# A change to a kernel

A Trainium2 kernel in raw Bass. Each change is traced through the code before it is run; then its result is given, and at the end why.

## The inputs

From the reference program:

~~~python
kernel_name = 'mk_metaformer_d2_conv_nchw96_d6ddd1'
~~~

The reference program's inputs, by name, type and shape:

~~~text
x: float32 [32, 96, 56, 56]
L0_conv_w_exp: float32 [576, 96]
L0_conv_g1: float32 [576]
L0_conv_b1: float32 [576]
L0_conv_m1: float32 [576]
L0_conv_v1: float32 [576]
L0_conv_w_dw: float32 [576, 1, 3, 3]
L0_conv_g2: float32 [576]
L0_conv_b2: float32 [576]
L0_conv_m2: float32 [576]
L0_conv_v2: float32 [576]
L0_conv_w_se1: float32 [24, 576]
L0_conv_b_se1: float32 [24]
L0_conv_w_se2: float32 [576, 24]
L0_conv_b_se2: float32 [576]
L0_conv_w_proj: float32 [96, 576]
L0_conv_g3: float32 [96]
L0_conv_b3: float32 [96]
L0_conv_m3: float32 [96]
L0_conv_v3: float32 [96]
L0_ffn_W1: float32 [384, 96]
L0_ffn_b1: float32 [384]
L0_ffn_W2: float32 [96, 384]
L0_ffn_b2: float32 [96]
L1_conv_w1: float32 [96, 96]
L1_conv_b1: float32 [96]
L1_conv_w21: float32 [96, 96]
L1_conv_b21: float32 [96]
L1_conv_w22: float32 [96, 96]
L1_conv_b22: float32 [96]
L1_conv_w3: float32 [96, 96]
L1_conv_b3: float32 [96]
L1_conv_gn1_w: float32 [96]
L1_conv_gn1_b: float32 [96]
L1_conv_gn2_w: float32 [96]
L1_conv_gn2_b: float32 [96]
L1_ffn_W1: float32 [384, 96]
L1_ffn_b1: float32 [384]
L1_ffn_W2: float32 [96, 384]
L1_ffn_b2: float32 [96]
~~~

## The kernel

This version passes the check below. Parts that the changes do not touch are left out, as marked.

~~~python
import concourse.bass as bass
from concourse import mybir
fp32, fp16, fp8, i32 = mybir.dt.float32, mybir.dt.float16, mybir.dt.float8e5, mybir.dt.int32
ALU = mybir.AluOpType
ACT = mybir.ActivationFunctionType
NIMG, C, HH, WW = 32, 96, 56, 56
NPOS = HH * WW
ROWS = 7
NT = HH // ROWS
TW = ROWS * WW
MID, SEH = 576, 24
NCH = MID // 128
CW = MID - NCH * 128
NCK = NCH + 1
NDV = NCH - 1
AHEAD = 2
PH = 4
UNITS, SLOTS = 3, 4
NGR = (MID - NDV * 128) // 32
PW = WW + 2
TAPS = 9
HALF = HH // 2
NTH = HALF // ROWS
QH = HALF // PH
EROWS = QH + 1
XROWS = PH * (2 * QH + 1)
HID, NHC = 4 * C, 4 * C // 128
GP = WW + 1
GLEN = (HH + 2) * GP + 2
SW = ROWS * GP
VR, VW = 32, NPOS // 32
VT = VR // NT
QUAD = 32
SEEDS, ITERS = 3, 3
NEWT = 3 * ITERS
RSQRT_SEED = float(0x5F3759DF - ITERS * (1 << 23) - (1 << 31))
EPS_BN, EPS_LNC, EPS_LNT, EPS_GN = 1e-3, 1e-6, 1e-5, 1e-5
EPS_B = (EPS_LNT, EPS_LNC, EPS_LNT)
RING = 3
NQ = C // 32
PERIOD = 10000
TIMES = {
    "SP": {
# ... lines 44 to 48 left out
        "fetch 1": (23421, 23468, 23500, 23694, 23795, 23804, 23816, 24004),
        "shift": (24280, 24537, 24766, 24807, 24939, 25277, 25313, 25954), "rstd 2": (28475,),
        "fetch 2": (29254, 29708, 30046, 30181, 30549, 30641, 30643, 30686),
        "store": (31436, 31483, 31621, 31905, 32012, 32030, 32068, 32260)},
    "PE": {
# ... lines 54 to 67 left out
        "var 1": (21940, 21985, 22137, 22201, 22281, 22542, 22696, 22738),
        "conv1": (23201, 23376, 23548, 23813, 24017, 24064, 24368, 24646), "gn 0": (25190,),
        "combo": (25552, 25585, 25836, 26019, 26230, 26289, 26408, 26488),
        "fold": (25616, 25620, 25947, 26278, 26288, 26458, 26498, 27128), "gn 1": (27314,), "gn_weights": (27522,),
        "conv3": (27625, 27737, 27780, 27809, 27869, 27937, 27967, 28014),
        "center 2": (27946, 27989, 27996, 28109, 28112, 28293, 28413, 28463),
# ... lines 74 to 87 left out
        "quant 0": (21290, 21458, 21677, 21801, 22142, 22277, 22517, 22684),
        "down 0": (21555, 21725, 21850, 21928, 22217, 22467, 22715, 22726),
        "center 1": (21858, 22095, 22155, 22163, 22624, 22911, 22998, 23033),
        "conv1": (23511, 23909, 23957, 24067, 24188, 24412, 24427, 24509), "gelu1": (24928, 25012, 25074, 25721),
        "combo": (25304, 25315, 25637, 25816, 26032, 26199, 26239, 26348),
        "fold": (25540, 26080, 26131, 26183, 26218, 26295, 26694, 26722),
        "center 2": (27666, 27839, 27981, 28149, 28288, 28294, 28401, 28404),
        "up 1": (29272, 29284, 29441, 29478, 30043, 30315, 30428, 30558),
        "quant 1": (29313, 29328, 29655, 29883, 30376, 30512, 30532, 30800),
        "down 1": (29598, 30011, 30142, 30231, 30489, 30756, 30787, 30970)},
    "DVE": {
        "rstd_a": (6141,), "norm_a": (6569, 6723, 6864, 7166, 7202, 7462, 7998, 8010),
        "dw 0 0": (7610, 7702, 8132, 8136, 8156, 8639, 8722, 8746, 8916),
        "dw 0 1": (10827, 10995, 11207, 11450, 11519, 11737, 11780, 12139, 12245),
        "dw 1 0": (12278, 12360, 12453, 12700, 12780, 12839, 12882, 13003, 13361),
        "dw 1 1": (13978, 14018, 14233, 14234, 14401, 14506, 14740, 14881, 15014),
        "dw 2 0": (15246, 15306, 15344, 15363, 15385, 15481, 15490, 15499, 15505),
        "dw 2 1": (15726, 15737, 16108, 16231, 16300, 16317, 16457, 16529, 16570), "se2": (17795,),
        "se3": (18063,), "x1": (18195, 18347, 18924, 19001, 19299, 19306, 19959, 20105), "rstd 0": (20183,),
        "norm 0": (20807, 20836, 21098, 21289, 21464, 21659, 21820, 21997),
        "quant 0": (21060, 21260, 21454, 21492, 21885, 22223, 22351, 22382),
        "add 0": (21486, 21852, 22021, 22112, 22310, 22375, 22646, 22735), "rstd 1": (22815,),
        "norm 1": (23185, 23316, 23581, 23860, 24157, 24201, 24254, 24385),
        "stats": (24348, 24485, 24542, 24543, 24721, 24895, 24977, 25003), "gn 0": (25175,),
        "sum": (26473, 26656, 26778, 26877, 26909, 26967, 27229, 27235), "gn 1": (27308,), "gn_weights": (27442,),
        "x2": (27446, 27512, 27581, 27584, 27789, 27900, 28309, 28614), "rstd 2": (28741,),
        "norm 2": (29094, 29122, 29226, 29228, 29341, 29420, 30009, 30075),
        "quant 1": (29195, 29217, 29412, 29831, 30084, 30091, 30110, 30568),
        "add 1": (29907, 30022, 30046, 30051, 30528, 30631, 30656, 30950)},
    "POOL": {
        "norm_a": (4007, 4903, 5096, 5325, 5773, 6384, 8893, 9938), "gn 0": (23979,)},
}
LEAD = {
    1: ("load_x", "center_a", "var_a", "rstd_a", "fetch_a", "norm_a", "save_s", "expand 0", "expand 1", "dw 0 0", "dw 0 1"),
    0: ("expand 2", "dw 1 0", "dw 1 1", "dw 2 0", "dw 2 1", "silu2 0", "silu2 1", "silu2 2", "texp 0", "texp 1",
        "texp 2", "tconv 0", "tconv 1", "tconv 2", "se1", "se2", "se3", "fetch_s", "proj", "x1", "center 0", "var 0",
        "rstd 0"),
    -2: ("fetch 2", "norm 2", "up 1", "quant 1", "down 1", "add 1", "store"),
}
WHOLE = ("load_x", "rstd_a", "rstd", "se1", "se2", "se3", "gn", "gn_weights")
USES_RING = ("center_a", "center", "expand", "texp", "tconv", "se1", "se2", "proj", "down", "fold")
def lead_of(family):
    return next((lead for lead, families in LEAD.items() if family in families), -1)
def timetable():
    plan = {engine: [] for engine in TIMES}
    for engine, families in TIMES.items():
        for family, times in families.items():
            name, *index = family.split()
            for t, time in enumerate(times):
                step = (name, *map(int, index)) if name in WHOLE else (name, *map(int, index), t)
                plan[engine] += [(PERIOD * m + time, m - lead_of(family), step) for m in range(NIMG)]
        plan[engine].sort()
    return plan
def with_banks():
    plan = timetable()
    read_at = {(i, step): time for engine in ("DVE", "ACT") for time, i, step in plan[engine]
               if engine == "ACT" or step[0] in ("x1", "se2")}
    last = {bank: None for bank in range(RING)}
    free = {bank: bank - PERIOD * NIMG for bank in range(RING)}
    sums = {}
    bank_of = {}
    out = {"PE": []}
    for _, i, step in plan["PE"]:
        bank = prev = None
        if step[0] in USES_RING:
            bank = min(free, key=lambda b: free[b])
            prev = last[bank]
            last[bank] = (step, i)
# ... lines 156 to 158 left out
        elif step[0] in ("var", "var_a") and step[-1] == 0:
# ... lines 160 to 166 left out
def program(nc, x, w, out, s_dram, var_dram):
    sb = nc.alloc_sbuf_tensor
    XFULL = [sb(f"x{n}", [128, NPOS], fp32) for n in range(2)]
    X = [buf[0:C, :] for buf in XFULL]
    XCA = sb("xc_a", [128, XROWS * WW], fp32)
    Hm = [sb(f"mid{n}", [128, PW * PW], fp32) for n in range(2)]
    ACC0 = [sb(f"conv0_{n}", [128, HALF * WW], fp32) for n in range(3)]
    ACC = [None] + [sb(f"conv{k}", [128, NPOS], fp32) for k in range(1, NCH)]
    ACC4 = sb("conv4", [128, HALF * WW], fp32)
    EB = sb("phases", [128, SLOTS, EROWS * PW], fp32)
    FB = sb("phases_on", [128, SLOTS, QH * PW], fp32)
    SQA = [sb(f"sq_a{n}", [128, TW], fp32) for n in range(2)]
    RA = [sb(f"r_a{n}", [C, TW], fp32) for n in range(2)]
    XN8 = [sb(f"xn8_{n}", [128, TW], fp8) for n in range(2)]
    XC0 = sb("xc_0", [C, NPOS], fp32)
    GFULL = sb("g", [128, GLEN], fp32)
    G = GFULL[0:C, :]
    XCB = G[:, 0:NPOS]
    SH = [sb(f"shifted{n}", [128, 4, SW], fp32) for n in range(2)]
    n16, n8 = NHC * TW, NHC * TW // 2
    HB = sb("hidden", [128, n16 + n8], fp32)
# ... lines 188 to 190 left out
    Q8 = [hidden8[:, n, :, :] for n in range(2)]
    T0 = sb("gelus", [128, NQ * TW], fp32)
    T = [buf[:, 0:NQ * TW].rearrange("p (m n) -> p m n", m=NQ) for buf in (T0, HB)]
    Y2 = [sb(f"ffn_out{n}", [C, TW], fp16) for n in range(2)]
    SQB = [sb(f"sq_b{n}", [128, TW], fp32) for n in range(2)]
    RB = [sb(f"r_b{n}", [C, TW], fp32) for n in range(2)]
    WEXP = sb("w_exp", [128, MID], fp32)
    BN = sb("bn", [128, 4, NCK], fp32)
    SCB = sb("bn_affine", [128, 2, NCK], fp32)
    WDW = sb("w_dw", [128, NDV, TAPS], fp32)
    WT = sb("w_phase", [128, NGR * 3 * 2], fp32)
    BSE2 = sb("b_se2", [128, NCK], fp32)
    WP = sb("w_proj", [128, NCK, C], fp32)
    WPS = sb("w_proj_gated", [128, NCK, C], fp32)
# ... lines 205 to 210 left out
    TWZ = sb("w_toeplitz", [128, NGR * 3 * 2, 32], fp32)
    CEN = sb("centering", [128, C], fp32)
    MEAN = sb("mean_w", [C, C], fp32)
    ROW = sb("row_select", [128, NT - 1 + QUAD], fp32)
    WL1 = sb("w_l1", [128, 4, C], fp32)
    VL1 = sb("v_l1", [C, 8], fp32)
    WC = sb("w_combo", [128, 2, C], fp32)
    FOLD = sb("fold", [128, 32], fp32)
# ... lines 219 to 223 left out
    SUMS = sb("pool_sums", [128, 2 * NDV + PH * UNITS], fp32)
    GATE = sb("gate", [128, 3, NCK], fp32)
    V = {th: sb(f"var_{th}", [VT * QUAD, VW], fp32) for th in "ab"}
    Y = {th: sb(f"rstd_{th}", [VT * QUAD, VW], fp32) for th in "ab"}
    TMP = {th: sb(f"newton_{th}", [VT * QUAD, VW], fp32) for th in "ab"}
    ST = sb("bn_stats", [C, NT, 6], fp32)
    GN = sb("gn_small", [C, 12], fp32)
    AG_M, AG_V, MU, DV, EV, GV, GY, GT, GA, GC, GM, B3C = range(12)
    ring = [nc.alloc_psum_tensor(f"bank{n}", [128, 512], fp32) for n in range(RING)]
    small_a, small_b = (nc.alloc_psum_tensor(f"sums_{th}", [128, 512], fp32) for th in "ab")
    PB = nc.alloc_psum_tensor("b_banks", [128, 3, 512], fp32)
    VPS = {"a": small_a[:, 0:VW], "c": small_a[:, 128:128 + VW], "b": small_b[:, 0:VW]}
    GNP = small_b[0:C, 400:404]
    names = """rows_cleared weights_loaded late_loaded constants_ready setup_dve setup_pool
        x_loaded centered_a squared_a varsummed_a seed_a rstd_a rstd_stored_a normed_a xplus_a s_stored
        expanded activated1 convolved activated2 t_expanded t_activated t_copied t_convolved t_activated2
        se_matmul se_scalar se_vector projected layer0_done
        centered_c squared_c varsummed_c seed_c rstd_c rstd_stored_c
        centered_b squared_b varsummed_b seed_b rstd_b rstd_stored_b normed_b
        up_done up_evacuated biased quantised down_done down_evacuated down_biased ffn_added
        conv1_done conv1_evacuated stats_done gn_vector gn_matmul gn_rstd gn_affine g_padded gelu1_done
        combos_done gelus_done folded z_stored w3_scaled conv3_done conv3_added""".split()
    sem = {n: nc.alloc_semaphore(n) for n in names}
    rstd_loaded = {th: [nc.alloc_semaphore(f"rstd_loaded_{th}{n}") for n in range(2)] for th in "ab"}
    s_loaded = [nc.alloc_semaphore(f"s_loaded{n}") for n in range(2)]
    shifted = [nc.alloc_semaphore(f"shifted{n}") for n in range(2)]
    stored = [nc.alloc_semaphore(f"stored{t}") for t in range(NT)]
    N_EXP = NDV * NT
    N_TE, N_TC = UNITS * SLOTS, UNITS * PH
    N_COPY = 2 * SLOTS
    N_DW = NDV * 2 * TAPS
    N_SHIFT = 5
    GN_V, GN_P = 7, 3
    def at(count):
        return max(count, 0)
    def tile(buf, t, p=C):
        return buf[0:p, t * TW:(t + 1) * TW]
    def conv(k, h, parity):
        return ACC[k][:, h * HALF * WW:(h + 1) * HALF * WW] if k else ACC0[2 if h else parity][:, :]
    def xc_tile(t, p=C):
        return XCA[0:p, WW + t * TW:WW + (t + 1) * TW]
    def xc_phase(s, h):
        return XCA[:, :].rearrange("p (q s w) -> p s q w", s=PH, w=WW)[:, s, QH * h:QH * h + EROWS, :]
    def slot_of(u, p):
        return (p, u) if u < 2 else (SLOTS + p % 2, p // 2)
    def phase_rows(buf, p, q, c):
        return buf[:, p, :].rearrange("p (q w) -> p q w", w=PW)[:, 0:q, c:c + WW]
    def conv_rows(u, r):
        half = conv(NDV, u, 0) if u < 2 else ACC4[:, :]
        return half.rearrange("p (q r w) -> p r q w", r=PH, w=WW)[:, r, :, :]
    def mid_rows(n, r, rows, c=1):
        return Hm[n][:, :].rearrange("p (h w) -> p h w", w=PW)[:, r:r + rows, c:c + WW]
    def g_rows(r, rows):
        a = (r + 1) * GP + 1
        return G[:, a:a + rows * GP].rearrange("p (h w) -> p h w", w=GP)[:, :, 0:WW]
    def g_pads():
        return G[:, 2 * GP:2 * GP + HH * GP].rearrange("p (h w) -> p h w", w=GP)[:, :, 0:1]
    def rows(ap):
        return ap.rearrange("p (h w) -> p h w", w=WW)
    def wait_sums(pe, prev):
        if prev is None:
            return
        (name, *a), i = prev
        if name == "var_a":
            pe.wait_ge(sem["seed_a"], at(3 * (i + 1) + 1))
        elif a[0] == 0:
            pe.wait_ge(sem["seed_c"], at(3 * i + 1))
        else:
            pe.wait_ge(sem["seed_b"], at(3 * (2 * (i - 1) + a[0] - 1) + 1))
# ... lines 293 to 318 left out
    def vector_newton(y, v, tmp, s, base):
        n = 0
        for it in range(ITERS):
# ... lines 322 to 328 left out
            nc.vector.scalar_tensor_tensor(out=y, in0=tmp, scalar=-3.0, in1=y,
                                           op0=ALU.add, op1=ALU.mult).then_inc(sem[s], 1)
            n += 3
    def vector_seed(y, v, s, base):
        nc.vector.wait_ge(sem[s], at(base + 1))
        nc.vector.tensor_scalar(y.bitcast(i32), v.bitcast(i32), 1, None, ALU.logical_shift_right)\
            .then_inc(sem[s], 1)
        nc.vector.wait_ge(sem[s], at(base + 2))
        nc.vector.tensor_scalar(y.bitcast(i32), y.bitcast(i32), -1.0, RSQRT_SEED, ALU.mult, ALU.add)\
            .then_inc(sem[s], 1)
    def sync_steps(sp):
        def rstd_out(th, bufs, count):
            sp.wait_ge(sem[f"rstd_{th}"], at(NEWT * count))
            dram = var_dram[th]
            slices = dram.rearrange("(t j c) -> j t c", t=NT, j=VT)
            for j in range(VT):
                sp.dma_start(slices[j, :, :], Y[bufs][QUAD * j:QUAD * j + NT, :])\
                    .then_inc(sem[f"rstd_stored_{th}"], 16)
        def rstd_in(row, t, stored_rows, buf, normed, norm_before):
            if t == 0:
                sp.wait_ge(sem[f"rstd_stored_{row}"], at(16 * VT * stored_rows))
            sp.wait_ge(sem[normed], at(norm_before))
            sp.dma_start(buf[:, :], var_dram[row][t * TW:(t + 1) * TW].partition_broadcast(C))\
                .then_inc(rstd_loaded["a" if row == "a" else "b"][t % 2], 16)
        for i, (name, *arg), _, _ in plan["SP"]:
            a, b, e, n, parity = i, i - 1, i - 2, i + 1, i % 2
            XA, XB = X[parity], X[1 - parity]
            has_next = n < NIMG
            if name == "load_x":
                for t in range(NT):
                    sp.wait_ge(stored[t], at(16 * b))
                if n == 1:
                    sp.wait_ge(sem["constants_ready"], 1)
                sp.dma_start(XA[:, :], x[n, :, :]).then_inc(sem["x_loaded"], 16)
            elif name == "rstd_a":
                sp.wait_ge(sem["normed_a"], at(NT * n))
                rstd_out("a", "a", n + 1)
                sp.wait_ge(sem["layer0_done"], at(NT * a))
            elif name == "fetch_a":
                t = arg[0]
                rstd_in("a", t, n + 1, RA[t % 2], "normed_a", NT * n + t - 1 if t >= 2 else 0)
            elif name == "save_s":
                store_s(sp, n, arg[0], XA)
            elif name == "rstd":
                L = arg[0]
                if L == 0:
                    sp.wait_ge(sem["normed_b"], at(NT * (3 * a - 2)))
                    rstd_out("c", "a", a + 1)
                else:
                    sp.wait_ge(sem["normed_b"], at(NT * (3 * b + 2 * (L - 1))))
                    rstd_out("b", "b", 2 * b + L)
            elif name == "fetch":
                L, t = arg
                m = e if L == 2 else b
                rstd_in("b" if L else "c", t, 2 * m + L if L else m + 1, RB[t % 2], "normed_b",
                        NT * (3 * m + L) + t - 1)
            elif name == "texp":
                u, p = arg
                sp.wait_ge(sem["t_activated"], at(N_TE * a + SLOTS * u + p + 1))
                sp.dma_start(FB[0:64, p, :], EB[64:128, p, 0:QH * PW]).then_inc(sem["t_copied"], 16)
                sp.dma_start(FB[64:128, p, :], EB[0:64, p, PW:EROWS * PW]).then_inc(sem["t_copied"], 16)
            elif name == "shift":
                t = arg[0]
                if t == 0:
                    sp.wait_ge(sem["g_padded"], at(3 * (b + 1)))
                sp.wait_ge(sem["gelu1_done"], at(NT // 2 * b + min((ROWS * t + ROWS) // (2 * ROWS) + 1, NT // 2)))
                sp.wait_ge(sem["combos_done"], at(NQ * (NT * b + t - 1)))
                a0 = (ROWS * t + 1) * GP + 1
                buf = SH[t % 2]
                sp.dma_start(buf[32:64, :, :], G[32:64, a0:a0 + SW].unsqueeze(1).to_broadcast([32, 4, SW]))\
                    .then_inc(shifted[t % 2], 16)
                for g, d in ((0, -1), (2, 1)):
                    sp.dma_start(buf[32 * g:32 * g + 32, 0, :], G[32 * g:32 * g + 32, a0 - d:a0 - d + SW])\
                        .then_inc(shifted[t % 2], 16)
                    src = bass.AP(tensor=GFULL, offset=32 * g * GLEN + a0 - d * GP - d,
                                  ap=[[GLEN, 32], [d, 3], [1, SW]])
                    sp.dma_start(buf[32 * g:32 * g + 32, 1:4, :], src).then_inc(shifted[t % 2], 16)
            elif name == "fetch_s":
                t = arg[0]
                if t == 0:
                    sp.wait_ge(sem["s_stored"], at(16 * NT * (a + 1)))
                    if has_next:
                        sp.wait_ge(sem["normed_a"], at(NT * (n + 1)))
                load_s(sp, a, t)
            elif name == "store":
                t = arg[0]
                sp.wait_ge(sem["ffn_added"], at(2 * NT * e + NT + t + 1))
                sp.dma_start(out[e, :, t * TW:(t + 1) * TW], tile(XA, t)).then_inc(stored[t], 16)
    def store_s(sp, n, t, XA):
        sp.wait_ge(sem["xplus_a"], at(NT * n + t + 1))
        sp.dma_start(s_dram[n, :, t * TW:(t + 1) * TW], tile(XA, t)).then_inc(sem["s_stored"], 16)
    def load_s(sp, a, t):
        sp.wait_ge(sem["layer0_done"], at(NT * a + t - 1 if t >= 2 else 0))
        sp.dma_start(RA[t % 2][:, :], s_dram[a, :, t * TW:(t + 1) * TW]).then_inc(s_loaded[t % 2], 16)
    def tensor_steps(pe):
        mm = nc.tensor.matmul
        def var_rows(th, t, sq):
            row = ROW[:, NT - 1 - t:NT - 1 - t + QUAD]
            for j in range(VT):
                last = mm(VPS[th][QUAD * j:QUAD * j + QUAD, :], row, sq[:, j * VW:(j + 1) * VW],
                          start=(t == 0), stop=(t == NT - 1))
            last.then_inc(sem[f"varsummed_{th}"], 1)
        for i, (name, *arg), bank, prev in plan["PE"]:
            a, b, e, n, parity = i, i - 1, i - 2, i + 1, i % 2
            XA, XB = X[parity], X[1 - parity]
            if name == "center_a":
                t = arg[0]
                if t == 0:
                    pe.wait_ge(sem["x_loaded"], at(16 * (n + 1)))
                wait_bank(pe, prev)
                mm(ring[bank][0:C, 0:TW], CEN[:, :], tile(XFULL[parity], t, 128), start=True, stop=True)\
                    .then_inc(sem["centered_a"], 1)
            elif name == "var_a":
                t = arg[0]
                if t == 0:
                    wait_sums(pe, prev)
                pe.wait_ge(sem["squared_a"], at(NT * n + t + 1))
                var_rows("a", t, SQA[t % 2])
            elif name == "expand":
                k, t = arg
                pe.wait_ge(sem["normed_a"], at(NT * (n if k < AHEAD else a) + t + 1))
                wait_bank(pe, prev)
                mm(ring[bank][:, 0:TW], WEXP[:, 128 * k:128 * k + 128], xc_tile(t, 128), start=True, stop=True)\
                    .then_inc(sem["expanded"], 1)
            elif name == "texp":
                u, p = arg
                group, h = slot_of(u, p)
                pe.wait_ge(sem["normed_a"], at(NT * a + (NT if h else NTH + 1)))
                wait_bank(pe, prev)
                m0 = NDV * 128 + 32 * group
# ... lines 459 to 489 left out
            elif name == "proj":
# ... lines 491 to 495 left out
                for k in range(NCH):
                    mm(o, WPS[:, k, :], tile(conv(k, t // NTH, parity), t % NTH, 128), start=(k == 0), stop=False)
                h = t // NTH
                mm(o, WPS[CW * h:CW * h + CW, NCH, :],
                   ACC4[CW * h:CW * h + CW, (t % NTH) * TW:(t % NTH + 1) * TW], start=False, stop=True)\
                    .then_inc(sem["projected"], 1)
            elif name == "center":
# ... lines 503 to 509 left out
                wait_bank(pe, prev)
                mm(ring[bank][0:C, 0:TW], CEN[:, :], tile(XFULL[1 - parity if L else parity], t, 128), start=True, stop=True)\
                    .then_inc(sem["centered_b" if L else "centered_c"], 1)
            elif name == "var":
# ... lines 514 to 559 left out
            elif name == "combo":
                t = arg[0]
                pe.wait_ge(shifted[t % 2], at(16 * N_SHIFT * (NT // 2 * b + t // 2 + 1)))
                for m in range(NQ):
                    if t:
                        pe.wait_ge(sem["gelus_done"], at(NQ * (NT * b + t - 1) + m + 1))
                    elif m == 0:
                        pe.wait_ge(sem["conv1_evacuated"], at(NT * (b + 1)))
                    for u in range(4):
                        last = mm(rows(PB[32 * u:32 * u + 32, m, 0:TW]), WC[:, u // 2, 32 * m:32 * m + 32],
                                  SH[t % 2][:, u, :].rearrange("p (h w) -> p h w", w=GP)[:, :, 0:WW],
                                  start=True, stop=True)
                    last.then_inc(sem["combos_done"], 1)
            elif name == "fold":
                t = arg[0]
                pe.wait_ge(sem["gelus_done"], at(NQ * (NT * b + t + 1)))
                wait_bank(pe, prev)
                for m in range(NQ):
# ... lines 578 to 588 left out
    def scalar_steps(act):
        f = nc.scalar.activation
        def center_out(src, xc, sq, s):
            f(xc, src, ACT.Copy)
            f(sq, src, ACT.Square).then_inc(sem[s], 1)
        for i, (name, *arg), bank, _ in plan["ACT"]:
            a, b, e, n, parity = i, i - 1, i - 2, i + 1, i % 2
            has_next = n < NIMG
            if name == "center_a":
                t = arg[0]
                if t == 0:
                    act.wait_ge(sem["expanded"], at(N_EXP * n))
                    act.wait_ge(sem["t_expanded"], at(N_TE * n))
                    act.wait_ge(sem["varsummed_c"], at(NT * a))
                    act.wait_ge(sem["xplus_a"], at(NT * n))
                act.wait_ge(sem["varsummed_a"], at(NT * n + t - 1))
                act.wait_ge(sem["centered_a"], at(NT * n + t + 1))
                center_out(ring[bank][0:C, 0:TW], xc_tile(t), SQA[t % 2][0:C, :], "squared_a")
            elif name == "expand":
                k, t = arg
# ... lines 609 to 611 left out
                act.wait_ge(sem["expanded"], at(N_EXP * m + NT * k + t + 1))
                f(mid_rows((k + (k < AHEAD) + parity) % 2, 1 + ROWS * t, ROWS), rows(ring[bank][:, 0:TW]), ACT.Silu)\
                    .then_inc(sem["activated1"], 1)
            elif name == "texp":
# ... lines 616 to 645 left out
            elif name == "center":
                L, t = arg
                o = ring[bank][0:C, 0:TW]
                if L == 0:
# ... lines 650 to 653 left out
                    act.wait_ge(sem["centered_c"], at(NT * a + t + 1))
                    center_out(o, tile(XC0, t), SQA[t % 2][0:C, :], "squared_c")
                else:
                    q = 2 * b + L - 1
# ... lines 658 to 660 left out
                    act.wait_ge(sem["centered_b"], at(NT * q + t + 1))
                    center_out(o, tile(XCB, t), SQB[t % 2][0:C, :], "squared_b")
            elif name == "up":
                g, t = arg
# ... lines 665 to 681 left out
            elif name == "conv1":
                t = arg[0]
                if t == 0:
                    act.wait_ge(sem["combos_done"], at(NQ * NT * b))
                act.wait_ge(sem["conv1_done"], at(NT * b + min(t + 2, NT)))
                f(g_rows(ROWS * t, ROWS), rows(PB[0:C, t % 3, 0:TW]), ACT.Identity, bias=VL1[:, 0:1])\
                    .then_inc(sem["conv1_evacuated"], 1)
            elif name == "gelu1":
                u = arg[0]
                if u == 0:
                    act.wait_ge(sem["gn_affine"], at(GN_P * (2 * b + 1)))
                r = g_rows(2 * ROWS * u, 2 * ROWS)
                f(r, r, ACT.Gelu, scale=GN[:, GA:GA + 1], bias=GN[:, GC:GC + 1]).then_inc(sem["gelu1_done"], 1)
            elif name == "combo":
                t = arg[0]
                act.wait_ge(sem["folded"], at(NT * b + t - 1))
                for m in range(NQ):
                    act.wait_ge(sem["combos_done"], at(NQ * (NT * b + t) + m + 1))
                    f(T[t % 2][:, m, :], PB[:, m, 0:TW], ACT.Gelu).then_inc(sem["gelus_done"], 1)
            elif name == "fold":
                t = arg[0]
                act.wait_ge(sem["folded"], at(NT * b + t + 1))
                f(tile(XCB, t), ring[bank][0:C, 0:TW], ACT.Copy).then_inc(sem["z_stored"], 1)
    def vector_steps(dve):
        v = nc.vector
        def seed(th, q, eps, bufs):
            dve.wait_ge(sem[f"varsummed_{th}"], at(NT * (q + 1)))
            dve.wait_ge(sem[f"rstd_{th}"], at(NEWT * q))
            dve.wait_ge(sem[f"rstd_stored_{th}"], at(16 * VT * q))
            s = f"seed_{th}"
            v.tensor_scalar(V[bufs][:, :], VPS[th], 1.0 / C, eps, ALU.mult, ALU.add).then_inc(sem[s], 1)
            vector_seed(Y[bufs][:, :], V[bufs][:, :], s, 3 * q)
            dve.wait_ge(sem[s], at(3 * (q + 1)))
            vector_newton(Y[bufs][:, :], V[bufs][:, :], TMP[bufs][:, :], f"rstd_{th}", NEWT * q)
        for i, (name, *arg), bank, _ in plan["DVE"]:
            a, b, e, n, parity = i, i - 1, i - 2, i + 1, i % 2
            XA, XB = X[parity], X[1 - parity]
            has_next = n < NIMG
            if name == "rstd_a":
                dve.wait_ge(sem["rstd_stored_c"], at(16 * VT * a))
                seed("a", n, EPS_LNC, "a")
            elif name == "norm_a":
                t = arg[0]
                dve.wait_ge(rstd_loaded["a"][t % 2], at(16 * (NT // 2 * n + t // 2 + 1)))
                v.tensor_tensor(xc_tile(t), xc_tile(t), RA[t % 2][:, :], ALU.mult)\
                    .then_inc(sem["normed_a"], 1)
            elif name == "dw":
                k, h, j = arg
                m = n if k == 0 else a
                dy, dx = divmod(j, 3)
                src = mid_rows((k + (k == 0) + parity) % 2, HALF * h + dy, HALF, c=dx)
                acc = rows(conv(k, h, parity ^ (k == 0)))
                before = N_DW * m + TAPS * (2 * k + h)
                if j == 0:
                    dve.wait_ge(sem["activated1"], at(N_EXP * m + NT * k + (NT if h else NTH + 1)))
                    if k == 0:
                        dve.wait_ge(sem["projected"], at(NT * (m if h else m - 1)))
                    v.tensor_scalar(acc, src, WDW[:, k, j:j + 1], None, ALU.mult).then_inc(sem["convolved"], 1)
                else:
                    dve.wait_ge(sem["convolved"], at(before + j))
                    v.scalar_tensor_tensor(out=acc, in0=src, scalar=WDW[:, k, j:j + 1], in1=acc,
                                           op0=ALU.mult, op1=ALU.add).then_inc(sem["convolved"], 1)
            elif name == "se2":
                dve.wait_ge(sem["se_matmul"], at(2 * a + 2))
                v.tensor_tensor(GATE[:, 0, :], ring[bank][:, 0:NCK], BSE2[:, :], ALU.add).then_inc(sem["se_vector"], 1)
            elif name == "se3":
                dve.wait_ge(sem["se_scalar"], at(2 * a + 2))
                v.tensor_scalar(GATE[:, 2, :], GATE[:, 1, :], 0.5, 0.5, ALU.mult, ALU.add)\
                    .then_inc(sem["se_vector"], 1)
                dve.wait_ge(sem["se_vector"], at(3 * a + 2))
                dve.wait_ge(sem["projected"], at(NT * a))
                v.tensor_tensor(WPS[:, :, :], WP[:, :, :],
                                GATE[:, 2, :].unsqueeze(2).to_broadcast([128, NCK, C]), ALU.mult)\
                    .then_inc(sem["se_vector"], 1)
            elif name == "x1":
                t = arg[0]
                if t == 0 and has_next:
# ... lines 759 to 762 left out
                dve.wait_ge(sem["projected"], at(NT * a + t + 1))
                v.scalar_tensor_tensor(out=tile(XA, t), in0=ring[bank][0:C, 0:TW], scalar=B3[:, :],
                                       in1=RA[t % 2][:, :], op0=ALU.add, op1=ALU.add)\
                    .then_inc(sem["layer0_done"], 1)
            elif name == "rstd":
                L = arg[0]
# ... lines 769 to 774 left out
            elif name == "norm":
# ... lines 776 to 778 left out
                if L == 1:
                    v.tensor_tensor(tile(XCB, t), tile(XCB, t), RB[t % 2][:, :], ALU.mult)\
                        .then_inc(sem["normed_b"], 1)
                else:
                    dve.wait_ge(sem["up_done"], at(NT * (2 * m + L // 2) + t - 1))
                    v.tensor_tensor(XN8[t % 2][0:C, :], tile(XCB if L else XC0, t), RB[t % 2][:, :], ALU.mult,
                                    saturate=False).then_inc(sem["normed_b"], 1)
            elif name == "quant":
# ... lines 787 to 789 left out
                for c in range(NHC):
                    last = v.tensor_scalar(Y16[t % 2][:, c, :], Y16[t % 2][:, c, :], B1Q[:, g, c:c + 1], 0.0,
                                           ALU.add, ALU.max)
                last.then_inc(sem["biased"], 1)
            elif name == "add":
                g, t = arg
                q = NT * (2 * (e if g else b) + g) + t
                dve.wait_ge(sem["down_evacuated"], at(q + 1))
                v.tensor_scalar(Y2[t % 2][:, :], Y2[t % 2][:, :], B2Q[:, g:g + 1], None, ALU.add)\
                    .then_inc(sem["down_biased"], 1)
                dve.wait_ge(sem["down_biased"], at(q + 1))
                v.tensor_tensor(tile(XA if g else XB, t), tile(XA if g else XB, t), Y2[t % 2][:, :], ALU.add)\
                    .then_inc(sem["ffn_added"], 1)
            elif name == "stats":
                t = arg[0]
                dve.wait_ge(sem["conv1_evacuated"], at(NT * b + t + 1))
                v.bn_stats(ST[:, t, :], g_rows(ROWS * t, ROWS)).then_inc(sem["stats_done"], 1)
            elif name == "gn":
                g = arg[0]
                q = 2 * b + g
                base = GN_V * q
                def col(c):
                    return GN[:, c:c + 1]
                def chained(k, ins):
                    ins.then_inc(sem["gn_vector"], 1)
                    dve.wait_ge(sem["gn_vector"], at(base + k))
                if g:
                    dve.wait_ge(sem["gelu1_done"], at(NT // 2 * (b + 1)))
                dve.wait_ge(sem["stats_done"], at(NT * (q + 1)))
                v.bn_aggr(GN[:, AG_M:AG_V + 1], ST[:, :, :]).then_inc(sem["gn_vector"], 1)
# ... lines 820 to 823 left out
                v.scalar_tensor_tensor(out=col(EV), in0=col(DV), scalar=col(DV), in1=col(AG_V),
                                       op0=ALU.mult, op1=ALU.add).then_inc(sem["gn_vector"], 1)
                dve.wait_ge(sem["gn_matmul"], at(5 * b + 2 * g + 2))
                v.tensor_scalar(col(GV), GNP[:, 1:2], 1.0, EPS_GN, ALU.mult, ALU.add)\
                    .then_inc(sem["gn_vector"], 1)
                vector_seed(col(GY), col(GV), "gn_vector", base + 4)
# ... lines 830 to 832 left out
                gain = VL1[:, 4 + 2 * g:5 + 2 * g]
                offset = VL1[:, 5 + 2 * g:6 + 2 * g]
                v.tensor_tensor(col(GA), col(GY), gain, ALU.mult).then_inc(sem["gn_affine"], 1)
                dve.wait_ge(sem["gn_affine"], at(GN_P * q + 1))
                v.tensor_tensor(col(GT), col(GA), col(MU), ALU.mult).then_inc(sem["gn_affine"], 1)
                dve.wait_ge(sem["gn_affine"], at(GN_P * q + 2))
                v.tensor_tensor(col(GC), offset, col(GT), ALU.subtract).then_inc(sem["gn_affine"], 1)
            elif name == "gn_weights":
                dve.wait_ge(sem["gn_affine"], at(GN_P * (2 * b + 2)))
                v.tensor_scalar(W3S[0:C, :], WL1[0:C, 3, :], GN[:, GA:GA + 1], None, ALU.mult)\
                    .then_inc(sem["w3_scaled"], 1)
                dve.wait_ge(sem["gn_matmul"], at(5 * (b + 1)))
                v.tensor_tensor(GN[:, B3C:B3C + 1], GNP[:, 2:3], VL1[:, 3:4], ALU.add)\
                    .then_inc(sem["w3_scaled"], 1)
            elif name == "sum":
                t = arg[0]
                dve.wait_ge(sem["z_stored"], at(NT * b + t + 1))
                v.bn_stats(ST[:, t, :], tile(XCB, t)).then_inc(sem["stats_done"], 1)
            elif name == "x2":
                t = arg[0]
                dve.wait_ge(sem["conv3_done"], at(NT * b + t + 1))
                v.scalar_tensor_tensor(out=tile(XB, t), in0=PB[0:C, t % 3, 0:TW], scalar=GN[:, B3C:B3C + 1],
                                       in1=tile(XB, t), op0=ALU.add, op1=ALU.add)\
                    .then_inc(sem["conv3_added"], 1)
    def gpsimd_steps(pool):
        g = nc.gpsimd
        for i, (name, *arg), _, _ in plan["POOL"]:
            a, b, e, n, parity = i, i - 1, i - 2, i + 1, i % 2
            XA, XB = X[parity], X[1 - parity]
            if name == "gn" and arg[0] == 0:
                pool.wait_ge(sem["conv1_done"], at(NT * (b + 1)))
                g.memset(g_pads(), 0.0).then_inc(sem["g_padded"], 1)
                g.memset(G[:, 0:GP + 1], 0.0).then_inc(sem["g_padded"], 1)
                g.memset(G[:, GLEN - GP - 1:], 0.0).then_inc(sem["g_padded"], 1)
            elif name == "norm_a":
                t = arg[0]
                pool.wait_ge(sem["normed_a"], at(NT * n + t + 1))
                g.tensor_tensor(tile(XA, t), tile(XA, t), xc_tile(t), ALU.add).then_inc(sem["xplus_a"], 1)
    w1_raw = X[0][:, 0:2 * HID].rearrange("p (f n) -> p f n", f=2)
    w2_raw = ACC0[0][:, 0:2 * NHC * C].rearrange("p (f c n) -> p f c n", f=2, c=NHC)
    bn3_rows = ACC0[0][:, 600:600 + 2 * C]
    b1_raw = ACC0[0][:, 1000:1000 + 2 * NHC].rearrange("p (f c) -> p f c", f=2)
    b2_raw = X[0][:, 1000:1002]
    ident = ACC[1][:, 0:128]
    bn1_rows = ACC[3][0:C + 1, 0:4 * MID]
    gain1, offset1, mean1, var1 = (bn1_rows[:, MID * n:MID * n + MID] for n in range(4))
    root1, tmp1 = (ACC[1][0:C + 1, MID * n + 128:MID * n + MID + 128] for n in range(2))
    loads = [(WEXP[0:C, :], w["w_exp"]), (bn1_rows, w["bn1"].partition_broadcast(C + 1)), (WT[:, :], w["w_phase"]), (BN[:, :, :], w["bn"]), (WDW[:, :, :], w["w_dw"]),
             (BSE2[:, :], w["b_se2"]), (WP[:, :, :], w["w_proj"]), (SE1[:, :, :], w["w_se1"]),
             (SE2, w["w_se2"]), (BSE1, w["b_se1"]), (BN3[:, :], w["bn3"]),
             (bn3_rows, w["bn3_gv"].partition_broadcast(128)), (WL1[0:C, :, :], w["w_l1"]),
             (VL1[:, :], w["v_l1"]), (WC[0:C + 1, :, :], w["w_combo"]), (w1_raw, w["w1"]), (w2_raw, w["w2"]), (b1_raw, w["b1"]),
             (b2_raw, w["b2"])]
    n_pool_setup = 9
    rv, ry, rt = (ACC[2][:, 256 * n:256 * n + NCK + 1 + C] for n in range(3))
    q8_tmp = Q8[0][:, 0, 0:2 * NHC]
    q8_tmp2 = Q8[1][0:C, 0, 0:2]
    def setup_vector(dve):
        v = nc.vector
        count = [0]
        def then(ins):
            count[0] += 1
            ins.then_inc(sem["setup_dve"], 1)
            dve.wait_ge(sem["setup_dve"], count[0])
        for buf in (*XFULL, *SQA, *SQB, *XN8, *SH, WEXP, CEN, WL1, WC, W3S, W1Q):
            then(v.memset(buf[(slice(C, 128),) + (slice(None),) * (len(buf.shape) - 1)], 0.0))
        v.memset(rv, 1.0).then_inc(sem["rows_cleared"], 1)
        dve.wait_ge(sem["rows_cleared"], 1)
        dve.wait_ge(sem["weights_loaded"], 16 * len(loads))
        then(v.tensor_scalar(rv[:, 0:NCK], BN[:, 3, :], 1.0, EPS_BN, ALU.mult, ALU.add))
        then(v.tensor_scalar(rv[0:C, NCK:NCK + 1], BN3[:, 3:4], 1.0, EPS_BN, ALU.mult, ALU.add))
        then(v.tensor_scalar(rv[:, NCK + 1:], bn3_rows[:, C:2 * C], 1.0, EPS_BN, ALU.mult, ALU.add))
        then(v.tensor_scalar(var1, var1, 1.0, EPS_BN, ALU.mult, ALU.add))
        for x, y, t in ((rv, ry, rt), (var1, root1, tmp1)):
            then(v.tensor_scalar(y.bitcast(i32), x.bitcast(i32), 1, None, ALU.logical_shift_right))
            then(v.tensor_scalar(y.bitcast(i32), y.bitcast(i32), -1.0, float(0x5F3759DF), ALU.mult, ALU.add))
            for _ in range(3):
                then(v.tensor_tensor(t, y, y, ALU.mult))
                then(v.tensor_tensor(t, t, x, ALU.mult))
                then(v.tensor_scalar(t, t, -0.5, 1.5, ALU.mult, ALU.add))
                then(v.tensor_tensor(y, y, t, ALU.mult))
        then(v.tensor_tensor(root1, root1, gain1, ALU.mult))
# ... lines 915 to 927 left out
        dve.wait_ge(sem["setup_pool"], n_pool_setup)
        for buf in SH:
            then(v.memset(buf[C:C + 1, :, :], 1.0))
        then(v.tensor_tensor(FOLD[:, :], ident[:, 0:32], ident[:, 32:64], ALU.add))
        then(v.tensor_tensor(FOLD[:, :], FOLD[:, :], ident[:, 64:96], ALU.add))
        then(v.tensor_tensor(FOLD[:, :], FOLD[:, :], ident[:, 96:128], ALU.add))
        shape = [128, NGR * 3 * 2, 32]
        then(v.tensor_tensor(TWZ[:, :, :], FOLD[:, :].unsqueeze(1).to_broadcast(shape),
                             WT[:, :].unsqueeze(2).to_broadcast(shape), ALU.mult))
        for buf in (EB, FB, XCA):
            then(v.memset(buf[tuple([slice(None)] * len(buf.shape))], 0.0))
        then(v.memset(XCA[C:C + 1, WW:WW + NPOS], 1.0))
        then(v.tensor_copy(W1Q[0:C, :, :], w1_raw, saturate=False))
# ... lines 941 to 945 left out
        dve.wait_ge(sem["constants_ready"], 1)
    def setup_gpsimd(pool):
        g = nc.gpsimd
        g.memset(CEN[0:C, :], -1.0 / C).then_inc(sem["setup_pool"], 1)
        g.memset(ident, 0.0).then_inc(sem["setup_pool"], 1)
        pool.wait_ge(sem["setup_pool"], 2)
        g.affine_select(out=CEN[0:C, :], in_=CEN[0:C, :], compare_op=ALU.not_equal, fill=1.0 - 1.0 / C,
                        base=0, pattern=[[-1, C]], channel_multiplier=1).then_inc(sem["setup_pool"], 1)
# ... lines 954 to 956 left out
        g.memset(ROW[:, :], 0.0).then_inc(sem["setup_pool"], 1)
        g.memset(GFULL[:, :], 0.0).then_inc(sem["setup_pool"], 1)
        g.memset(Hm[0][:, :], 0.0).then_inc(sem["setup_pool"], 1)
        g.memset(Hm[1][:, :], 0.0).then_inc(sem["setup_pool"], 1)
        pool.wait_ge(sem["setup_pool"], n_pool_setup)
        g.memset(ROW[0:C, NT - 1:NT], 1.0).then_inc(sem["late_loaded"], 1)
        pool.wait_ge(sem["late_loaded"], 1)
    plan = with_banks()
    with nc.Block() as block:
        @block.sync
        def _(sp):
            sp.wait_ge(sem["rows_cleared"], 1)
            for dst, src in loads:
                sp.dma_start(dst, src).then_inc(sem["weights_loaded"], 16)
            sync_steps(sp)
            for t in range(NT):
                sp.wait_ge(stored[t], 16 * NIMG)
        @block.gpsimd
        def _(pool):
            setup_gpsimd(pool)
            pool.wait_ge(sem["constants_ready"], 1)
            gpsimd_steps(pool)
        @block.vector
        def _(dve):
            setup_vector(dve)
            dve.wait_ge(sem["late_loaded"], 1)
            vector_steps(dve)
        @block.scalar
        def _(act):
            act.wait_ge(sem["constants_ready"], 1)
            act.wait_ge(sem["late_loaded"], 1)
            scalar_steps(act)
        @block.tensor
        def _(pe):
            pe.wait_ge(sem["constants_ready"], 1)
            pe.wait_ge(sem["late_loaded"], 1)
            tensor_steps(pe)
def kernel(**inputs):
# ... lines 995 to 998 left out
    def chunks(v):
        full = v[:NCH * 128].reshape(NCH, 128, *v.shape[1:])
        last = np.concatenate([v[NCH * 128:]] * 2)[None]
        return np.ascontiguousarray(np.moveaxis(np.concatenate([full, last]), 0, 1))
    def phases(v):
        t = np.zeros((PH, 32, NGR, 3, 2), np.float32)
        taps = v.reshape(NGR, 32, 3, 3).transpose(1, 0, 2, 3)
        for r in range(2):
            for dy in range(3):
                t[r + dy, :, :, :, r] = taps[:, :, dy, :]
        return t.reshape(128, NGR * 3 * 2)
# ... lines 1010 to 1035 left out
    ap = {n: nc.dram_tensor(f"in_{n}", v.shape, fp32, kind="ExternalInput").ap() for n, v in arrays.items()}
    out = nc.dram_tensor("out", (NIMG, C, NPOS), fp32, kind="ExternalOutput").ap()
    s_dram = nc.dram_tensor("x_plus_norm", (NIMG, C, NPOS), fp32).ap()
    var_dram = {th: nc.dram_tensor(f"rstd_row_{th}", (NPOS,), fp32).ap() for th in "abc"}
# ... lines 1040 to 1043 left out
~~~

## The check

Each version is built for the chip and then run in the instruction-level simulator with its race detector on. The run must end, and the outputs must be finite and agree with the reference within bounds. A version can fail by a data race, a semaphore race, a deadlock, NaN or inf, wrong values, a read of memory that it has not written, or a refusal by the build. The simulator fills memory that was never written with NaN and refuses most reads of bytes that still belong to an earlier tile.

## Change 1, to the kernel above

~~~diff
--- before.py
+++ after.py
@@ -115,7 +115,8 @@
         "quant 1": (29195, 29217, 29412, 29831, 30084, 30091, 30110, 30568),
         "add 1": (29907, 30022, 30046, 30051, 30528, 30631, 30656, 30950)},
     "POOL": {
-        "norm_a": (4007, 4903, 5096, 5325, 5773, 6384, 8893, 9938), "gn 0": (23979,)},
+        "norm_a": (4007, 4903, 5096, 5325, 5773, 6384, 8893, 9938), "gn 0": (23979,),
+        "shift": (24280, 24537, 24766, 24807, 24939, 25277, 25313, 25954)},
 }
 LEAD = {
     1: ("load_x", "center_a", "var_a", "rstd_a", "fetch_a", "norm_a", "save_s", "expand 0", "expand 1", "dw 0 0", "dw 0 1"),
@@ -397,12 +398,7 @@
                 buf = SH[t % 2]
                 sp.dma_start(buf[32:64, :, :], G[32:64, a0:a0 + SW].unsqueeze(1).to_broadcast([32, 4, SW]))\
                     .then_inc(shifted[t % 2], 16)
-                for g, d in ((0, -1), (2, 1)):
-                    sp.dma_start(buf[32 * g:32 * g + 32, 0, :], G[32 * g:32 * g + 32, a0 - d:a0 - d + SW])\
-                        .then_inc(shifted[t % 2], 16)
-                    src = bass.AP(tensor=GFULL, offset=32 * g * GLEN + a0 - d * GP - d,
-                                  ap=[[GLEN, 32], [d, 3], [1, SW]])
-                    sp.dma_start(buf[32 * g:32 * g + 32, 1:4, :], src).then_inc(shifted[t % 2], 16)
+                shift_group(sp, t, 0, -1)
             elif name == "fetch_s":
                 t = arg[0]
                 if t == 0:
@@ -414,6 +410,13 @@
                 t = arg[0]
                 sp.wait_ge(sem["ffn_added"], at(2 * NT * e + NT + t + 1))
                 sp.dma_start(out[e, :, t * TW:(t + 1) * TW], tile(XA, t)).then_inc(stored[t], 16)
+    def shift_group(queue, t, g, d):
+        a0 = (ROWS * t + 1) * GP + 1
+        buf = SH[t % 2]
+        queue.dma_start(buf[32 * g:32 * g + 32, 0, :], G[32 * g:32 * g + 32, a0 - d:a0 - d + SW])\
+            .then_inc(shifted[t % 2], 16)
+        src = bass.AP(tensor=GFULL, offset=32 * g * GLEN + a0 - d * GP - d, ap=[[GLEN, 32], [d, 3], [1, SW]])
+        queue.dma_start(buf[32 * g:32 * g + 32, 1:4, :], src).then_inc(shifted[t % 2], 16)
     def store_s(sp, n, t, XA):
         sp.wait_ge(sem["xplus_a"], at(NT * n + t + 1))
         sp.dma_start(s_dram[n, :, t * TW:(t + 1) * TW], tile(XA, t)).then_inc(sem["s_stored"], 16)
@@ -868,6 +871,13 @@
                 t = arg[0]
                 pool.wait_ge(sem["normed_a"], at(NT * n + t + 1))
                 g.tensor_tensor(tile(XA, t), tile(XA, t), xc_tile(t), ALU.add).then_inc(sem["xplus_a"], 1)
+            elif name == "shift":
+                t = arg[0]
+                if t == 0:
+                    pool.wait_ge(sem["g_padded"], at(3 * (b + 1)))
+                pool.wait_ge(sem["gelu1_done"], at(NT // 2 * b + min((ROWS * t + ROWS) // (2 * ROWS) + 1, NT // 2)))
+                pool.wait_ge(sem["combos_done"], at(NQ * (NT * b + t - 1)))
+                shift_group(pool, t, 2, 1)
     w1_raw = X[0][:, 0:2 * HID].rearrange("p (f n) -> p f n", f=2)
     w2_raw = ACC0[0][:, 0:2 * NHC * C].rearrange("p (f c n) -> p f c n", f=2, c=NHC)
     bn3_rows = ACC0[0][:, 600:600 + 2 * C]
~~~

### Trace

1. The diff, hunk by hunk.
- `TIMES["POOL"]` gains `"shift"` with the eight times SP already has, so the Pool plan gains eight steps per image.
- In `sync_steps`, the loop over `((0, -1), (2, 1))` becomes `shift_group(sp, t, 0, -1)`. SP keeps the broadcast to `buf[32:64]` and the two copies for partitions 0 to 31.
- `shift_group` is new: two DMAs into `SH[t % 2]`, each adding 16 to `shifted[t % 2]`.
- `gpsimd_steps` gains a `shift` branch with SP's three waits (`g_padded`, `gelu1_done`, `combos_done`), then `shift_group(pool, t, 2, 1)` for partitions 64 to 95.

2. Count on `shifted`. SP issues 1 + 2 DMAs and Pool 2, five in all, matching `N_SHIFT = 5`. PE waits for `16 * N_SHIFT * (NT // 2 * b + t // 2 + 1)`: at b=0, 80 for t=0, 80 on the other semaphore for t=1, 160 for t=2, 320 for t=7. Could the next use of a slot fill the count early? The step at t=2 waits for `combos_done >= NQ * 1 = 3` on both queues, which needs PE to have passed the wait at 80 for t=0. All five DMAs of t=0 have therefore completed. This closes for both slots, middle trips included (t=5 waits for 12, after the combos of t=3).

3. Addresses and legality. For g=2, d=1, t=0: a0 = 8*57... precisely `(ROWS * t + 1) * GP + 1` = 1*57+1 = 58, and SW = 399. The source starts at 58-1 = 57, and the stepped source at offset 64*GLEN + 58 - 57 - 1 = 64*GLEN + 0, with step 1 and count 3, so it stays in the row. At t=7, a0 = 50*57+1 = 2851; the reads end below 3250, under GLEN = 58*57+2 = 3308. Both sides are SBUF fp32 with partitions in dim 0 only, so no cast or transpose is involved. A DMA from the Pool queue is allowed.

4. Data ordering for Pool's copies. `g_padded` at 3 covers its own memsets, `gelu1_done` covers the rows read, and `combos_done` covers the slot's old readers. At t=0, `min(7 // 14 + 1, 4)` = 1, which covers rows 0 to 13; the shift for d=1 reads rows -1 to 6. At t=7 it is min(56 // 14 + 1, 4) = 4. These close as they did on SP. The partitions written by the two queues are disjoint. PE is the only printed reader of the slot and its count includes both queues.

5. Neighbours on Pool. An entry is `(PERIOD * m + time, m - lead_of(family), step)`. `norm_a` has lead 1, so n = m; `gn` and `shift` fall to lead -1, so b = m. For image 0 the Pool steps of lead -1 are: gn 0 at 23979, shift t=0 at 24280, t=1 at 24537, t=2 at 24766, t=3 at 24807, t=4 at 24939, and so on to 25954. Image 2's `norm_a` has m = 2: t=0 at 20000 + 4007 = 24007, t=1 at 24903, t=2 at 25096. Sorted, Pool runs gn 0 (image 0), `norm_a` (image 2, t=0), shift (image 0, t=0). The remaining lines of `with_banks`, which build the final plan, are partly left out; the printed part sorts each engine's list by time.

6. Does `norm_a` of image 2 on Pool finish without the shift behind it? Pool waits `pool.wait_ge(sem["normed_a"], at(NT * n + t + 1))` = 8*2 + 0 + 1 = 17. The DVE `norm_a` step makes this increment: `v.tensor_tensor(xc_tile(t), ...).then_inc(sem["normed_a"], 1)`. Images 0 and 1 give 16, so the 17th is DVE's `norm_a` of image 2, t=0, planned at 20000 + 6569 = 26569. On Pool it is listed at 24007, well before its producer's planned time. With only `norm_a` and `gn` there, lateness did not matter, since gn 0 at 23979 stood ahead of it.

7. What stands before 26569 on DVE? `"sum": (26473, ...)` for image 0 has lead -1, so b = 0 and t = 0 at 26473. That is 96 earlier than `norm_a` of image 2. DVE runs its steps in plan order, and `sum` blocks on `dve.wait_ge(sem["z_stored"], at(NT * b + t + 1))` = 1.

8. What raises `z_stored` to 1? ACT's `fold` t=0, which waits `folded >= 1`. `folded` is the name for PE's `fold`; its increment is in left-out lines, but PE's fold begins with `pe.wait_ge(sem["gelus_done"], at(NQ * (NT * b + t + 1)))` = 3. `gelus_done` comes from ACT's `combo` t=0, waiting `combos_done >= 1, 2, 3`. PE's `combo` t=0 first waits `shifted[0] >= 80`.

9. Who brings `shifted[0]` to 80 at b=0? SP's three DMAs give 48. The other 32 come only from Pool's `shift_group(pool, 0, 2, 1)`, behind Pool's wait at 17. Could SP's next use of slot 0 (t=2) supply them? It waits for `combos_done >= 3`, which PE has not raised. So 48 is the ceiling.

10. The ring: Pool `norm_a` (image 2, t=0) needs DVE `norm_a` (image 2, t=0); that lies behind DVE `sum` (image 0, t=0); that needs ACT fold, PE fold, ACT combo and PE combo of image 0, t=0; that needs Pool's shift t=0, which lies behind Pool's `norm_a`. Could the wait on Pool be skipped past? A sequencer `wait_ge` on Pool holds that engine's later instructions, and a DMA waits on the issuing sequencer before dispatch, as the Trainium skill's DMA page says. Every link is a program-order wait, so no timing avoids it.

11. Is the other possible escape, an earlier `normed_a` surplus, real? `normed_a` gets one increment per DVE `norm_a` step, 8 per image; 17 needs image 2. The only printed increments are those. SP's own copy escaped this ring because SP's `shift` order did not sit behind a Pool wait on `normed_a`.

12. Weighing. Counts, addresses and overlap of the moved copies close by `combos_done` and the count of 80. The ring in steps 6 to 10 is certain on every schedule and is met at image 0's first combo, before any output is finished. The forecast is a deadlock: PE held at `shifted[0] >= 80` with the value at 48, Pool held at `normed_a >= 17` with the value at 16.

Verdict before the run: it deadlocks (chance of passing: 3 in 100).

### Result

The version deadlocked.

~~~text
DeadlockException: Deadlock detected!
simulate(): machine quiescent with 9 timeline(s) still parked — deadlock:
  Core 0: PL waits for DVE, DVE waits for PE, PE waits for PL.
  Core 0: PL is stuck at I-7465 (TensorTensor, kernel.py:873): normed_a (Sem113) is 16 and must be >= 17. DVE I-9861 (TensorTensor, kernel.py:729) would add 1, but comes 19 instructions after I-9824, where DVE is stuck; 239 more instructions would add to it.
  Core 0: DVE is stuck at I-9824 (EventSemaphore, just before kernel.py:715): varsummed_a (Sem109) is 22 and must be >= 24. PE I-45550 (Matmult, kernel.py:431) would add 1, but comes 29 instructions after I-45517, where PE is stuck; 233 more instructions would add to it.
  Core 0: PE is stuck at I-45517 (EventSemaphore, just before kernel.py:572): shifted0 (Sem173) is 48 and must be >= 80. PL I-7469 (DMACopy, kernel.py:416) would add 16, but comes 2 instructions after I-7465, where PL is stuck; 636 more instructions would add to it.
  Core 0: SP is stuck at I-329 (DMACopy, kernel.py:399): combos_done (Sem160) is 0 and must be >= 3. PE I-45521 (Matmult, kernel.py:572) would add 1, but comes 4 instructions after I-45517, where PE is stuck; 767 more instructions would add to it.
  Core 0: ACT is stuck at I-28597 (Activation, kernel.py:703): combos_done (Sem160) is 0 and must be >= 1. PE 
~~~

## Trying a fix

Steps 5 to 10 found this fault: PL is held at normed_a 16 of 17, ahead of the DMACopy that would lift shifted0 from 48 to 80. A repair must plan Pool's image 2 norm_a steps after image 0's last shift, at 25954; DVE's own times, from 6569, do so.

~~~diff
--- before.py
+++ after.py
@@ -116,5 +116,5 @@
         "add 1": (29907, 30022, 30046, 30051, 30528, 30631, 30656, 30950)},
     "POOL": {
-        "norm_a": (4007, 4903, 5096, 5325, 5773, 6384, 8893, 9938), "gn 0": (23979,),
+        "norm_a": (6569, 6723, 6864, 7166, 7202, 7462, 8893, 9938), "gn 0": (23979,),
         "shift": (24280, 24537, 24766, 24807, 24939, 25277, 25313, 25954)},
 }
~~~

Pool now runs gn 0, then all eight shifts of image 0, then norm_a of image 2 from 26569, and likewise for later images. Its last shift needs 18 combos, none of which needs xplus_a of image 2 on printed lines. Counts and addresses stay. The risk is SP's left-out save_s times: a save_s placed before SP's shift t=5 would close a new ring through xplus_a. That is unlikely, since it must follow fetch_a. Chance of passing: 88 in 100.

The patched version stopped with an error in the simulator.

~~~text
RuntimeError: Attempt to update semaphore #173 shifted0 in software dma but it must start at 0 and instead its value is 16
~~~

### A second try, on top of the first

The run shows that the first fault is gone and another one that it hid now shows: Pool now reaches its first shift. The message says that a software DMA updates semaphore #173, shifted0, which must start at 0 but holds 16. SP's three `dma_start` calls and Pool's two in `shift_group` all add 16 to `shifted[t % 2]`, and one of SP's had completed when Pool's came. Pool's DMAs are software-generated, and the Trainium skill's DMA page asks for a dedicated semaphore that is 0 at first DMA use. The line `shift_group(pool, t, 2, 1)` set it off. A repair that keeps Pool's copies can give Pool its own pair, one per slot, leave SP's 3 DMAs on `shifted`, and make PE's combo wait for 48 and 32 per use. shifted1 has the same slip.

~~~diff
--- before.py
+++ after.py
@@ -249,4 +249,5 @@
     s_loaded = [nc.alloc_semaphore(f"s_loaded{n}") for n in range(2)]
     shifted = [nc.alloc_semaphore(f"shifted{n}") for n in range(2)]
+    shifted_pool = [nc.alloc_semaphore(f"shifted_pool{n}") for n in range(2)]
     stored = [nc.alloc_semaphore(f"stored{t}") for t in range(NT)]
     N_EXP = NDV * NT
@@ -254,5 +255,5 @@
     N_COPY = 2 * SLOTS
     N_DW = NDV * 2 * TAPS
-    N_SHIFT = 5
+    N_SHIFT, N_SHIFT_POOL = 3, 2
     GN_V, GN_P = 7, 3
     def at(count):
@@ -399,5 +400,5 @@
                 sp.dma_start(buf[32:64, :, :], G[32:64, a0:a0 + SW].unsqueeze(1).to_broadcast([32, 4, SW]))\
                     .then_inc(shifted[t % 2], 16)
-                shift_group(sp, t, 0, -1)
+                shift_group(sp, t, 0, -1, shifted[t % 2])
             elif name == "fetch_s":
                 t = arg[0]
@@ -411,11 +412,11 @@
                 sp.wait_ge(sem["ffn_added"], at(2 * NT * e + NT + t + 1))
                 sp.dma_start(out[e, :, t * TW:(t + 1) * TW], tile(XA, t)).then_inc(stored[t], 16)
-    def shift_group(queue, t, g, d):
+    def shift_group(queue, t, g, d, done):
         a0 = (ROWS * t + 1) * GP + 1
         buf = SH[t % 2]
         queue.dma_start(buf[32 * g:32 * g + 32, 0, :], G[32 * g:32 * g + 32, a0 - d:a0 - d + SW])\
-            .then_inc(shifted[t % 2], 16)
+            .then_inc(done, 16)
         src = bass.AP(tensor=GFULL, offset=32 * g * GLEN + a0 - d * GP - d, ap=[[GLEN, 32], [d, 3], [1, SW]])
-        queue.dma_start(buf[32 * g:32 * g + 32, 1:4, :], src).then_inc(shifted[t % 2], 16)
+        queue.dma_start(buf[32 * g:32 * g + 32, 1:4, :], src).then_inc(done, 16)
     def store_s(sp, n, t, XA):
         sp.wait_ge(sem["xplus_a"], at(NT * n + t + 1))
@@ -564,4 +565,5 @@
                 t = arg[0]
                 pe.wait_ge(shifted[t % 2], at(16 * N_SHIFT * (NT // 2 * b + t // 2 + 1)))
+                pe.wait_ge(shifted_pool[t % 2], at(16 * N_SHIFT_POOL * (NT // 2 * b + t // 2 + 1)))
                 for m in range(NQ):
                     if t:
@@ -878,5 +880,5 @@
                 pool.wait_ge(sem["gelu1_done"], at(NT // 2 * b + min((ROWS * t + ROWS) // (2 * ROWS) + 1, NT // 2)))
                 pool.wait_ge(sem["combos_done"], at(NQ * (NT * b + t - 1)))
-                shift_group(pool, t, 2, 1)
+                shift_group(pool, t, 2, 1, shifted_pool[t % 2])
     w1_raw = X[0][:, 0:2 * HID].rearrange("p (f n) -> p f n", f=2)
     w2_raw = ACC0[0][:, 0:2 * NHC * C].rearrange("p (f c n) -> p f c n", f=2, c=NHC)
~~~

Pool's semaphores start at 0 and only Pool's DMAs raise them, 32 per use of a slot; SP's rise by 48. PE waits for both before it reads the slot, and each queue's next use waits for `combos_done` past those reads, so neither count fills early. The last values, 6144 and 4096, stay modest. Remaining risks are a left-out reader of `shifted`, and the left-out SP times, since the run may have stopped at the first software DMA before any later ring could show. Chance of passing: 86 in 100.

The patched version passed the check.

The runs confirm that the reordered Pool plan and the separate semaphores together pass; the patch, not run on a chip, cures both faults and keeps Pool's copies. In try 1, "must" is too strong: a Pool `norm_a` step may not stand ahead of a shift that its DVE producer depends on, and whether that takes in all eight shifts rests on left-out times of SP and PE. "DVE's own times" holds for six; 8893 and 9938 are Pool's. One "DMACopy" adds 16; 48 to 80 takes two.

## Why change 1 failed

The deciding rule for the deadlock, from the code and the first message, is that Pool issues in its planned order and a wait holds what follows. In the passing kernel the Pool `norm_a` wait was harmless: all five shift DMAs were on SP, and "gn 0", whose memsets they wait for, stood ahead of it. On a chip (not run), the same waits would hang: the Trainium skill's hang-debugging page lists unsatisfiable semaphore waits as a cause.

The second rule, from the second run's message, is that a semaphore raised by a software DMA must be 0 when the first such DMA uses it. A shared total of five DMAs is right in arithmetic and still breaks it. Before the change every DMA on `shifted` was issued from SP, so no software DMA touched it.

The trace in hindsight. The forecast of a deadlock was right. Steps 5, 6 and 9 decided it.

Step 7 is false where it says that "`sum` blocks" DVE at 26473. DVE never gets there: `rstd_a` of image 2, at 20000 + 6141 = 26141, stands 332 earlier and waits for `varsummed_a` at 24, with 22 reached; by the message, the missing increments come from PE matmuls behind the held combo. The detour through ACT in steps 8 and 10 is thus a second, later path round the same ring, not the reported one.

Steps 2 and 3 missed a second fault, which the deadlock hid. Step 2 added SP's and Pool's DMAs into one total, and step 3 allowed Pool's queue without asking what its DMAs need of their semaphore. Step 12 therefore closed the counts too early.

Step 5 leaned on left-out parts of `with_banks`, and step 8 on the unprinted increment of `folded`. The first result settles Pool's order. The patched version runs to the end, so `folded` does rise there, but its place in a ring was never tested.

To carry over. When DMAs are moved to another engine's in-order queue, merge the two planned lists by time across loop rounds. For each wait that now stands ahead of a moved DMA, follow its producer back and see whether that producer needs the DMA, starting from the earliest blocking step on each engine. Then check the completion semaphore as well: DMAs moved to Pool need one of their own that is 0 at its first use, and where other DMAs stay on the old queue the reader waits for both.
